# A change to a kernel

A Trainium2 kernel in raw Bass. Each change is traced through the code before it is run; then its result is given, and at the end why.

## The inputs

From the reference program:

~~~python
kernel_name = 'mk_hybrid_d1_jaxref_r8_1a0f43'
~~~

The reference program's inputs, by name, type and shape:

~~~text
L0_attn_a_x: float32 [2, 1024, 256]
L0_attn_a_Wq: float32 [256, 256]
L0_attn_a_Wk: float32 [256, 256]
L0_attn_a_Wv: float32 [256, 256]
L0_attn_a_Wo: float32 [256, 256]
L0_attn_b_attn_norm_w: float32 [256]
L0_attn_b_Wq: float32 [256, 256]
L0_attn_b_Wk: float32 [256, 256]
L0_attn_b_Wv: float32 [256, 256]
L0_attn_b_conv_q: float32 [256, 4]
L0_attn_b_conv_k: float32 [256, 4]
L0_attn_b_conv_v: float32 [256, 4]
L0_attn_b_Wbeta: float32 [32, 256]
L0_attn_b_out_norm_w: float32 [256]
L0_attn_b_Wout: float32 [256, 256]
L0_attn_b_mlp_norm_w: float32 [256]
L0_attn_b_Wgate: float32 [704, 256]
L0_attn_b_Wup: float32 [704, 256]
L0_attn_b_Wdown: float32 [256, 704]
L0_ffn_w_up_q: int32 [1024, 256]
L0_ffn_w_up_scale: float32 [1024, 4]
L0_ffn_b_up: float32 [1024]
L0_ffn_w_up_lora_a: float32 [256, 16]
L0_ffn_w_up_lora_b: float32 [16, 1024]
L0_ffn_w_down_q: int32 [256, 1024]
L0_ffn_w_down_scale: float32 [256, 16]
L0_ffn_b_down: float32 [256]
L0_ffn_w_down_lora_a: float32 [1024, 16]
L0_ffn_w_down_lora_b: float32 [16, 256]
~~~

## The kernel

This version passes the check below. Parts that the changes do not touch are left out, as marked.

~~~python
import concourse.bass as bass
from concourse import mybir
from contextlib import ExitStack
F32 = mybir.dt.float32
BF16 = mybir.dt.bfloat16
I32 = mybir.dt.int32
ACT = mybir.ActivationFunctionType
ALU = mybir.AluOpType
AX = mybir.AxisListType
B, T, D = 2, 1024, 256
H, DK = 32, 8
W = 128
NB = T // W
BT = B * W
KT = D // 128
HH = D // 128
HPH = H // HH
FF = 1024
FT = FF // 128
RANK = 16
QBLK = 64
INTER = 704
IT = (INTER + 127) // 128
TAPS = 4
C = 4
NC_ = W // C
VH = 2
VR = DK // VH
# ... lines 29 to 36 left out
LOG_EXP_SET = "natural_log_exp_and_others"
LN_EPS, RMS_EPS, L2_MIN2 = 1e-5, 1e-6, 1e-24
HALF = FT // 2
SUB = 32
# ... lines 41 to 46 left out
def layer_program(nc, a):
    with ExitStack() as ctx:
        def sb(name, shape, dt=F32):
            return ctx.enter_context(nc.sbuf_tensor(name, shape, dt))
        def sem(name):
            return ctx.enter_context(nc.semaphore(name))
        q_pieces = nc.dram_tensor("q_pieces", (NB, 3, HH, 128, B, W), BF16, kind="Internal").ap()
        k_pieces = nc.dram_tensor("k_pieces", (3, HH, 128, B, W + T), BF16, kind="Internal").ap()
# ... lines 55 to 58 left out
        ident = sb("ident", [128, 128])
        ones = sb("ones", [128, 128])
        head_sum = sb("head_sum", [128, 128])
        to_lanes = sb("to_lanes", [128, B * HH, 128])
        edge_mask_f = sb("edge_mask_f", [128, 2 * SUB])
        tri_mask_f = sb("tri_mask_f", [128, 2 * W])
        identb = sb("identb", [128, 128], BF16)
        edge_mask = sb("edge_mask", [128, 2 * SUB], BF16)
        tri_mask = sb("tri_mask", [128, 2 * W], BF16)
        stack_cols = sb("stack_cols", [128, 2])
        eps = sb("eps", [128, 6])
        wqkv_a = sb("wqkv_a", [128, KT, 3 * D])
        wo_a = sb("wo_a", [128, KT, D])
        wqkv_b = sb("wqkv_b", [128, KT, 3 * D])
        wbeta = sb("wbeta", [128, KT, B, 128])
        wout_b = sb("wout_b", [128, KT, D])
        wgu = sb("wgu", [128, KT, 2 * INTER])
        wdown_b = sb("wdown_b", [128, IT, D])
        norm_w = sb("norm_w", [128, 3, KT])
        conv_w = sb("conv_w", [128, 3, HH, TAPS])
        w_up = sb("w_up", [128, KT, FF])
        w_dn = sb("w_dn", [128, FT, D])
# ... lines 81 to 85 left out
        tok_c = sb("tok_c", [128, B, D])
        feat_c = sb("feat_c", [128, KT, B, W])
# ... lines 88 to 91 left out
        sq = sb("sq", [128, D])
# ... lines 93 to 100 left out
        x2 = sb("x2", [128, B, D])
        z = sb("z", [128, B, D])
        x2_c = sb("x2_c", [128, B, D])
        z_c = sb("z_c", [128, B, D])
        hid = sb("hid", [128, FT, BT])
        hid_c = sb("hid_c", [128, HALF, BT])
        sqk = sb("sqk", [128, 2, HH * BT])
        conv = sb("conv", [128, 3, HH * BT])
        pieces = conv[:].bitcast(BF16).rearrange("p s (a t) -> p (s a) t", a=2).rearrange("p (s j) t -> p s j t", s=2)
        rest = sqk
        x_next = x2
        tok_next = sqk[:, 0].rearrange("p (b d) -> p b d", b=B)
        q_stack = sb("q_stack", [128, 2, HPH, W], BF16)
        k_stack = sb("k_stack", [128, 2, HPH, 2 * W], BF16)
# ... lines 115 to 128 left out
        tm = sb("tm", [128, NC_, C, C])
        mm_ = sb("mm_", [128, C, C, NC_])
        tmp_t = sb("tmp_t", [128, NC_, C])
        k_til = sb("k_til", [128, NC_, C, DK])
        tmp_k = prodk.rearrange("p h b q c -> p (h b q c)")[:, 0:NC_ * C * DK].rearrange("p (c i k) -> p c i k", i=C, k=DK)
        lane_buf = sb("lane_buf", [128, NC_ * VR * C * (DK + 1)])
        first = lane_buf[:].rearrange("p (c v i k) -> p c v i k", v=VR, i=C, k=DK + 1)
        tmp_v = sb("tmp_v", [128, NC_, VR, C])
        u_l = sb("u_l", [128, NC_, VR, C])
        pair_l = u_l[:].rearrange("p c v i -> p (c v i)").rearrange("p (a c) -> p a c", c=NC_)
        state = sb("state", [128, NC_ + 1, VR, DK, C + 1])
        out_terms = lane_buf[:, 0:VR * W // 2 * (DK + C)].rearrange("p (v c i e) -> p v c i e", v=VR, i=C, e=DK + C)
        o_l = k_l[:].rearrange("p k t -> p (k t)")[:, 0:VR * W].rearrange("p (v c i) -> p v c i", v=VR, i=C)
        o_t = q_l[:, 0:DK // 2].rearrange("p k t -> p (k t)").rearrange("p (h b t) -> p h b t", h=HH, b=B)
        o_n = q_l[:, DK // 2:DK].rearrange("p k t -> p (k t)").rearrange("p (h b t) -> p h b t", h=HH, b=B)
        gate = probs[:, 0].rearrange("p (i t) -> p i t", i=2)
# ... lines 145 to 153 stand in the diff
        consts_cast = sem("consts_cast")
        weights_scaled = sem("weights_scaled")
        zeroed = sem("zeroed")
        pad_out = sem("pad_out")
        x_loaded = sem("x_loaded")
        x_used = sem("x_used")
        vstep = sem("vstep")
# ... lines 161 to 175 left out
        rest1 = sem("rest1")
        piece2 = sem("piece2")
        piece3 = sem("piece3")
        v_done = sem("v_done")
# ... lines 180 to 182 left out
        stack_init = sem("stack_init")
# ... lines 184 to 251 left out
        out_stored = sem("out_stored")
        inner = [(i, min(128, INTER - 128 * i)) for i in range(IT)]
        N_UNITS = B * H // 2
        STACK_DMAS = 2 * len(PIECE_PAIRS) + 1
# ... lines 256 to 262 stand in the diff
            (conv_w[:], a["conv_w"]),
            (wqkv_b[:], a["wqkv_b"].rearrange("(k p) n -> p k n", p=128)),
            (wbeta[:], a["wbeta"].rearrange("(k p) b n -> p k b n", p=128)),
            (norm_w[:], a["norm_w"]),
# ... lines 267 to 281 stand in the diff
        def terms_of(engine, cs, steps=range(C)):
            qc = q_l[:].rearrange("p k (c i) -> p i c k", i=C)
            n_c = cs.stop - cs.start
            for i in steps:
                for v in range(VR):
                    engine.tensor_tensor(out_terms[:, v, :, i, 0:DK], state[:, cs, v, :, C], qc[:, i, cs, :], ALU.mult)
                last = engine.tensor_tensor(
                    out_terms[:, :, :, i, DK:DK + C],
                    mm_[:, i, :, cs].rearrange("p j (o c) -> p o c j", o=1).broadcast_to([128, VR, n_c, C]),
                    u_l[:, cs].rearrange("p c v j -> p v c j"), ALU.mult)
# ... lines 292 to 323 stand in the diff
                sp.dma_start(x_next[:], x_v[bass.ds(n, 1)].rearrange("n p b d -> (n p) b d")).then_inc(x_loaded, 16)
            def load_residual(n):
                sp.wait_ge(x_used, n + 1)
                sp.dma_start(x_in[:], x_v[bass.ds(n, 1)].rearrange("n p b d -> (n p) b d")).then_inc(x_again, 16)
            def load_stacks(n, g):
                b, hh = divmod(g, HH)
                sp.dma_start(q_stack[MROW:MROW + 3, g % 2], a["zero_rows"]).then_inc(stacks_in[g % 2], 16)
                for r, (i, j) in enumerate(PIECE_PAIRS):
                    rows = slice(r * DK, (r + 1) * DK)
                    sp.dma_start(q_stack[rows, g % 2], q_pieces[bass.ds(n, 1), i, hh, :, b, :].rearrange(
                        "n (h d) t -> d (n h) t", d=DK)).then_inc(stacks_in[g % 2], 16)
                    sp.dma_start(k_stack[rows, g % 2], k_pieces[j, hh, :, b, bass.ds(n * W, 2 * W)].rearrange(
                        "(h d) t -> d h t", d=DK)).then_inc(stacks_in[g % 2], 16)
            def load_pad(n):
                for ring in range(2):
                    sp.dma_start(k_stack[PADROW:PADROW + 1, ring],
                                 a["pad_row"][:, n * W:(n + 2) * W].rearrange("a (o t) -> a o t", o=1)
                                 .broadcast_to([1, HPH, 2 * W])).then_inc(pad_in, 16)
            def pieces_to_dram(n):
                sp.wait_ge(piece3, n * 2 + 2)
                for p in range(3):
# ... lines 345 to 347 left out
                    for hh in range(HH):
                        sp.dma_start(k_pieces[p, hh, :, :, bass.ds(n * W + W, W)],
                                     pieces[:, 1, p, hh * BT:(hh + 1) * BT].rearrange("p (b t) -> p b t", b=B)
                                     ).then_inc(pieces_out, 16)
            def load_max(n, g):
                sp.wait_ge(m_copied, n * NG + g + 1)
                for j in range(3):
                    sp.dma_start(q_stack[MROW + j:MROW + j + 1, g % 2], m_rows[j * HPH:(j + 1) * HPH, g % 2, :]
# ... lines 356 to 364 left out
            def to_lanes_dma(n, after_c):
                sp.wait_ge(unit_ready, n * 2 + 2)
                sp.wait_ge(silu_ready, n * 3 + 3)
                for s, dst in enumerate((lane_q, lane_k, lane_v)):
                    for hh in range(HH):
                        sp.dma_start(dst[:, hh].rearrange("b p t -> p b t"),
# ... lines 371 to 375 left out
                for src, dst in ((lane_q, q_l), (lane_k, k_l)):
                    sp.dma_start(dst[:].rearrange("p k t -> p (k t)"),
                                 src.rearrange("b hh (h o d) t -> (b hh h) o (d t)", o=1, d=DK)
                                 .broadcast_to([B * H, VH, DK * W])).then_inc(lanes_in, 16)
                sp.dma_start(v_l[:].rearrange("p k t -> p (k t)"),
                             lane_v.rearrange("b hh (h v) t -> (b hh h) (v t)", v=VR)).then_inc(lanes_in, 16)
            def body(t, scan=True, following=True, front=True):
# ... lines 383 to 403 left out
                    load_residual(t + 2)
                if following:
                    to_lanes_dma(n, scan)
                if scan:
# ... lines 408 to 417 stand in the diff
            body(-1, scan=False)
            with sp.Fori(0, NB - 2) as t:
                body(t)
            body(NB - 2, front=False)
            body(NB - 1, following=False, front=False)
            sp.wait_ge(out_stored, 16 * NB + 16)
        @block.gpsimd
        def _(pool):
            pool.memset(q_stack[:], 0.0).then_inc(zeroed, 1)
            pool.memset(v_ext[:], 0.0).then_inc(gstep, 1)
            pool.wait_ge(gstep, 1)
            pool.memset(v_ext[:, :, :, :, DK:DK + 1], 1.0).then_inc(zeroed, 1)
            pool.memset(raw[:], 0.0).then_inc(zeroed, 1)
# ... lines 431 to 437 stand in the diff
                nonlocal steps
                steps += 1
                ins.then_inc(gstep, 1)
                pool.wait_ge(gstep, steps)
            def first_terms(n):
                pool.wait_ge(scanned, n + 1)
                terms_of(pool, slice(0, NC_ // 2)).then_inc(terms_ready, 1)
            def ffn_bias(n):
                pool.wait_ge(x1_ready, n + 1)
                pool.wait_ge(tok_ready, n * 3 + 2)
                for b in range(B):
                    last = pool.tensor_tensor(x1[:, b], x1[:, b], b_dn[:], ALU.add)
                last.then_inc(x1b_ready, 1)
            def residual(n):
                pool.wait_ge(y_ready, n + 1)
                pool.tensor_tensor(x2_c[:], x2_c[:], z_c[:], ALU.add).then_inc(xy_ready, 1)
            def ffn_bias_c(n):
                pool.wait_ge(tok_c_ready, n * 2 + 2)
                for b in range(B):
                    last = pool.tensor_tensor(z_c[:, b], z_c[:, b], b_dn[:], ALU.add)
                last.then_inc(x3b_ready, 1)
            def til(n):
# ... lines 460 to 462 left out
                for j in range(C):
                    for i in range(j, C):
                        dst = first[:, :, :, i, DK] if j == 0 else tmp_v[:, :, :, i]
                        last = pool.tensor_tensor(dst, tm[:, :, i, j:j + 1].broadcast_to([128, NC_, VR]),
                                                  vc[:, :, :, j], ALU.mult)
                    if j:
                        done(last)
                        last = pool.tensor_tensor(first[:, :, :, j:C, DK], first[:, :, :, j:C, DK],
                                                  tmp_v[:, :, :, j:C], ALU.add)
                    done(last)
                pool.nop().then_inc(til_ready, 1)
            def body(t, scan=True, following=True):
# ... lines 475 to 485 left out
                pool.sem_clear(gstep)
            body(-1, scan=False)
            with pool.Fori(0, NB - 2) as t:
                body(t)
            body(NB - 2)
# ... lines 491 to 500 stand in the diff
                steps += 1
                ins.then_inc(astep, 1)
                act.wait_ge(astep, steps)
            def rsqrt(dst, src, tmp, e, scale):
                done(act.activation(tmp, src, ACT.Ln, bias=eps[:, e:e + 1], scale=scale))
                return act.activation(dst, tmp, ACT.Exp, scale=-0.5)
# ... lines 507 to 521 left out
            def hold(n):
                act.wait_ge(z_ready, n + 1)
                act.wait_ge(out_stored, n * 16 + 16)
# ... lines 525 to 532 left out
            def piece_second(n):
                for s in range(2):
                    act.wait_ge(rest1, n * 2 + s + 1)
                    act.copy(pieces[:, s, 1], rest[:, s]).then_inc(piece2, 1)
            def values_out(n):
                act.wait_ge(qkv_done, n * 3 + 3)
                for b in range(B):
                    last = act.copy(v_ext[:, b, 1, :, 0:DK],
                                    bank[2][:, b * D:(b + 1) * D].rearrange("p (h d) -> p h d", d=DK))
                last.then_inc(v_done, 1)
# ... lines 543 to 581 left out
            def ffn(n, lo, hi):
                for i in range(lo, hi):
                    act.wait_ge(hid_done, n * FT + i + 1)
                    act.activation(hid[:, i, :], bank[1 + i % 2][:, 0:BT], ACT.Relu,
                                   bias=b_up[:, i:i + 1]).then_inc(hid_ready, 1)
            def norms_z(n):
# ... lines 588 to 591 left out
                rsqrt(rstd[:], lnv[:], lnt[:], 1, 1.0 / D).then_inc(sq_rstd, 1)
# ... lines 593 to 601 left out
            def silu_twice(n, s):
# ... lines 603 to 605 left out
                if s < 2:
                    act.wait_ge(silu_ready, n * 3 + s + 1)
                    act.activation(sqk[:, s], conv[:, s], ACT.Square).then_inc(sq_ready, 1)
            def l2_norms(n):
                for s in range(2):
# ... lines 611 to 613 left out
                    act.activation(sqk[:, s], sqk[:, s], ACT.Exp, scale=-0.5).then_inc(rn_ready, 1)
# ... lines 615 to 620 left out
            def output_rstd(n):
                act.wait_ge(oss_done, n + 1)
                rsqrt(rs_o[:], bank[6][:, 0:BT], rs_o[:], 1, 1.0 / D).then_inc(ors_ready, 1)
            def y_norm(n):
# ... lines 625 to 627 left out
                rsqrt(rstd_c[:], lnv_c[:], lnt_c[:], 1, 1.0 / D).then_inc(rstd_c_ready, 1)
            def gate_of(n, i):
                m = inner[i][1]
                act.wait_ge(gu_done, n * IT + i + 1)
                if i >= 2:
                    act.wait_ge(act_ready, n * IT + i - 1)
# ... lines 634 to 637 left out
            def ffn_c(n, lo, hi):
                for i in range(lo, hi):
                    act.wait_ge(hid_c_done, n * FT + i + 1)
# ... lines 641 to 644 left out
            def body(t, scan=True, following=True, front=True):
# ... lines 646 to 656 left out
                if following:
                    ffn(n, 2, FT)
# ... lines 659 to 682 left out
                if scan:
                    for i in range(2, IT):
                        gate_of(t, i)
                nc.scalar.preload_act_table_set(LOG_EXP_SET)
# ... lines 687 to 689 left out
                    norm_c(t)
                if following:
                    pairs_out(n)
                if scan:
# ... lines 694 to 708 stand in the diff
                body(t)
            body(NB - 2, front=False)
            body(NB - 1, following=False, front=False)
        AHEAD = 4
# ... lines 713 to 715 left out
        AHEAD = 4
        MAX_AT = [16 + k // PER for k in range(2 * UPG)] + [69 + k // PER for k in range(2 * UPG)]
        PIECES_AT = [(0, 18), (1, 20), (2, 71), (3, 73)]
        OUT_AT, NEXT_AT = (50, 68), (90, 98)
# ... lines 720 to 757 stand in the diff
                steps += 1
                ins.then_inc(vstep, 1)
                return steps
            def done(ins):
                dve.wait_ge(vstep, mark(ins))
            def flat(x):
                return x[:].rearrange("p b d -> p (b d)")
            def variance(src, st, m_v, ready):
                for b in range(B):
                    last = dve.bn_stats(st[:, b], src[:, b])
                done(last)
# ... lines 769 to 771 left out
            def subtract_scale(src, dst, m_v, rs, rs_sem, rs_count):
                dve.wait_ge(rs_sem, rs_count)
                for b in range(B):
                    last = dve.tensor_scalar(dst[:, b], src[:, b], m_v[:, b, 0:1], rs[:, b:b + 1],
                                             ALU.subtract, ALU.mult)
                return last
            def normalise(src, dst, st, m_v, rs, ready, rs_sem, rs_count):
                variance(src, st, m_v, ready)
                return subtract_scale(src, dst, m_v, rs, rs_sem, rs_count)
# ... lines 781 to 785 left out
            def rests_first(n):
                for s in range(2):
                    dve.wait_ge(piece1, n * 2 + s + 1)
                    dve.tensor_tensor(rest[:, s], bank[6 + s][:], pieces[:, s, 0], ALU.subtract).then_inc(rest1, 1)
# ... lines 790 to 799 left out
            def max_piece(n, g, step, before):
                nm = nmx[:, g]
                if step == 0:
                    dve.wait_ge(max_done, n * N_UNITS + (g + 1) * UPG)
                    return mark(dve.tensor_scalar(nm, mx[:, g], -1.0, None, ALU.mult))
                dve.wait_ge(vstep, before)
# ... lines 806 to 813 left out
            def out_scale(n, g):
# ... lines 815 to 818 left out
                dve.tensor_tensor(
                    tok[:, b, hh * 128:(hh + 1) * 128].rearrange("p (h d) -> p h d", d=DK), ov[:, :, 0:DK],
                    rden[:].rearrange("p (h o) -> p h o", o=1).broadcast_to([128, HPH, DK]),
                    ALU.mult).then_inc(o_scaled, 1)
            def first_residual(n):
# ... lines 824 to 826 left out
                dve.nop().then_inc(x1_ready, 1)
                normalise(x1, tok, stats, mv, rstd, vars_ready, rstd_ready, n * 2 + 1).then_inc(tok_ready, 1)
            def second_residual(n, after_c):
# ... lines 830 to 834 left out
                dve.nop().then_inc(x_used, 1)
# ... lines 836 to 843 left out
            def convolve(n, s, front):
# ... lines 845 to 847 left out
                for tap in range(TAPS):
                    for hh in range(HH):
                        src = raw[:, s, hh, :, tap:tap + W]
                        dst = conv[:, s, hh * BT:(hh + 1) * BT].rearrange("p (b t) -> p b t", b=B)
# ... lines 852 to 867 left out
            def units(n):
                for s in range(2):
                    dve.wait_ge(rn_ready, n * 2 + s + 1)
                    dve.tensor_tensor(conv[:, s], conv[:, s], sqk[:, s], ALU.mult).then_inc(unit_ready, 1)
# ... lines 872 to 897 left out
            def inverse_rows(n):
# ... lines 899 to 908 left out
                dve.nop().then_inc(tm_ready, 1)
# ... lines 910 to 939 left out
            def scan(n, lo, hi, following, front):
# ... lines 941 to 944 left out
                for c in range(lo, hi):
# ... lines 946 to 951 left out
                    dve.wait_ge(vstep, at)
# ... lines 953 to 955 left out
                    dve.wait_ge(vstep, at)
# ... lines 957 to 962 left out
                    dve.wait_ge(vstep, at)
# ... lines 964 to 966 left out
                    dve.wait_ge(vstep, at)
                    if (c + 1) * (DK + 1) >= NC_ // 2 * (DK + C) > c * (DK + 1):
                        dve.nop().then_inc(scanned, 1)
# ... lines 970 to 986 left out
            def y_of(n):
                dve.wait_ge(wout_done, n + 1)
                dve.wait_ge(held, n + 1)
                dve.tensor_tensor(flat(z_c), bank[6][:], flat(z_c), ALU.add).then_inc(y_ready, 1)
# ... lines 991 to 996 left out
            def act_of(n, i):
                m = inner[i][1]
                dve.wait_ge(gate_ready, n * IT + i + 1)
                if i == HALF:
                    dve.wait_ge(mlp_half, n + 1)
                dve.tensor_tensor(hid_c[0:m, i % HALF], bank[6 + i % 2][0:m, BT:2 * BT], gate[0:m, i % 2],
                                  ALU.mult).then_inc(act_ready, 1)
# ... lines 1004 to 1018 left out
            def body(t, has_scan=True, following=True, front=True):
# ... lines 1020 to 1032 left out
                if following:
                    out_scale(n, 3)
                    dve.wait_ge(o_scaled, n * 4 + 4)
                    dve.nop().then_inc(tok_ready, 1)
# ... lines 1037 to 1074 left out
                if has_scan:
                    for i in range(HALF, IT):
# ... lines 1077 to 1086 left out
                    inverse_head(n)
                    inverse_rows(n)
                    til_keys(n)
                    scan(n, 0, AHEAD, False, False)
# ... lines 1091 to 1100 stand in the diff
                body(t)
            body(NB - 2, front=False)
# ... lines 1103 to 1121 stand in the diff
                for k in range(KT):
                    for b in range(B):
                        at = (k * B + b) * W
                        last = pe.transpose(dst_bank[:, at:at + W], src[:, b, k * 128:(k + 1) * 128], ident[:])
# ... lines 1126 to 1136 left out
            def to_tokens(dst, src, w, tiles):
                for b in range(B):
                    for k, m in tiles:
                        last = pe.matmul(dst[:, b * D:(b + 1) * D], src[0:m, k, b * W:(b + 1) * W],
                                         w[0:m, k, :], start=(k == 0), stop=(k == tiles[-1][0]))
                return last
            def to_tokens_c(w, tiles, final):
                for b in range(B):
                    for k, m in tiles:
                        last = pe.matmul(bank[4 + b][:, 0:D], hid_c[0:m, k % HALF, b * W:(b + 1) * W],
                                         w[0:m, k, :], start=(k == 0), stop=(k == final))
                return last
            def queries_keys(n, s):
                if s == 0:
                    pe.wait_ge(feat_next, n + 1)
                for hh in range(HH):
                    for k in range(KT):
                        last = pe.matmul(bank[6 + s][:, hh * BT:(hh + 1) * BT],
                                         wqkv_a[:, k, s * D + hh * 128:s * D + (hh + 1) * 128],
                                         fc[:, k], start=(k == 0), stop=(k == KT - 1))
                last.then_inc(qkv_done, 1)
            def values_in(n, b):
                for k in range(KT):
                    last = pe.matmul(bank[2][:, b * D:(b + 1) * D], feat_c[:, k, b, :],
                                     wqkv_a[:, k, 2 * D:3 * D], start=(k == 0), stop=(k == KT - 1))
                if b == B - 1:
                    last.then_inc(qkv_done, 1)
            def scores_max(n, g, lo, hi):
                if lo == 0:
                    pe.wait_ge(stacks_in[g % 2], (n * (NG // 2) + g // 2 + 1) * 16 * STACK_DMAS)
                for v in range(lo, hi):
# ... lines 1168 to 1172 left out
                    for e in range(2):
                        pe.matmul(edges[:, :, e * W:e * W + SUB], identb[:],
                                  edge_mask[:, e * SUB:(e + 1) * SUB].rearrange("p (o s) -> p o s", o=1)
                                  .broadcast_to([128, 2, SUB]), start=(e == 0), stop=False, skip_group_check=True)
                    for hp in range(2):
                        for s in range(W // SUB):
                            last = pe.matmul(pb[s * SUB:(s + 1) * SUB, hp * SPAN:(hp + 1) * SPAN],
                                             q_stack[:, g % 2, 2 * v + hp, s * SUB:(s + 1) * SUB],
# ... lines 1181 to 1183 left out
            def turn_max(n, g):
# ... lines 1185 to 1189 left out
                pe.transpose(bank_b[0:5 * HPH, 0:W], mpieces[:, g].rearrange("p j h -> p (j h)"),
                             identb[:]).then_inc(m_turned, 1)
# ... lines 1192 to 1230 left out
            def attention(n, after_c, front):
                for pair in range(NG // 2):
# ... lines 1233 to 1239 left out
                    if pair == 0:
                        pe.wait_ge(v_done, n + 1)
                        if after_c:
                            pe.wait_ge(out_stored, n * 16)
# ... lines 1244 to 1265 left out
                to_tokens(bank[1], f, wo_a, [(k, 128) for k in range(KT)]).then_inc(wo_done, 1)
                if front:
                    values_in(n + 1, 1)
            def ffn_up(n, lo, hi, front):
                if lo == 0:
                    turn_a(n, 2)
                    pe.wait_ge(x1_ready, n + 1)
                    if front:
                        pe.wait_ge(v_done, n + 2)
                for i in range(lo, hi):
                    if i >= 2:
                        pe.wait_ge(hid_ready, n * FT + i - 1)
# ... lines 1278 to 1281 left out
            def ffn_down(n):
                pe.wait_ge(hid_ready, n * FT + FT)
                to_tokens(bank[3], hid, w_dn, [(k, 128) for k in range(FT)]).then_inc(ffn_done, 1)
# ... lines 1285 to 1298 left out
            def square_sums(n):
                for s in range(2):
                    pe.wait_ge(raw_ready, n * 3 + s + 1)
                    pe.wait_ge(sq_ready, n * 2 + s + 1)
                    pe.matmul(bank[1 + s][:], head_sum[:], sqk[:, s], start=True, stop=True).then_inc(ss_done, 1)
# ... lines 1304 to 1312 left out
            def output_sums(n, front):
                pe.wait_ge(osq_ready, n + 1)
                if front:
                    pe.wait_ge(rest1, n * 2 + 6)
# ... lines 1317 to 1320 left out
            def output_product(n):
                pe.wait_ge(on_ready, n + 1)
                pe.wait_ge(ors_ready, n + 1)
                to_tokens(bank[6], o_n.rearrange("p k b t -> p k (b t)"), wout_b,
                          [(k, 128) for k in range(KT)]).then_inc(wout_done, 1)
            def gate_up(n, i):
# ... lines 1327 to 1330 left out
                if i >= 2:
                    pe.wait_ge(act_ready, n * IT + i - 1)
                for g in range(2):
                    for k in range(KT):
                        last = pe.matmul(bank[6 + i % 2][0:m, g * BT:(g + 1) * BT],
                                         wgu[:, k, g * INTER + 128 * i:g * INTER + 128 * i + m],
                                         fc[:, k], start=(k == 0), stop=(k == KT - 1))
                last.then_inc(gu_done, 1)
            def mlp_down(n, half, following):
                if half == 0:
                    if following:
                        pe.wait_ge(beta_exp, n + 2)
                    pe.wait_ge(act_ready, n * IT + HALF)
                    to_tokens_c(wdown_b, inner[:HALF], IT - 1).then_inc(mlp_half, 1)
                else:
                    pe.wait_ge(act_ready, n * IT + IT)
                    to_tokens_c(wdown_b, inner[HALF:], IT - 1).then_inc(mlp_done, 1)
            def ffn_c_up(n, lo, hi):
                for i in range(lo, hi):
                    if i == 0:
                        pe.wait_ge(feat_c_ready, n * 2 + 2)
                    if i >= 2:
                        pe.wait_ge(hid_c_ready, n * FT + i - 1)
                    for k in range(KT):
                        last = pe.matmul(bank[6 + i % 2][:, 0:BT], w_up[:, k, i * 128:(i + 1) * 128],
                                         fc[:, k], start=(k == 0), stop=(k == KT - 1))
                    last.then_inc(hid_c_done, 1)
            def ffn_c_down(n, half):
                pe.wait_ge(hid_c_ready, n * FT + (half + 1) * HALF)
                to_tokens_c(w_dn, [(k, 128) for k in range(half * HALF, (half + 1) * HALF)], FT - 1
                            ).then_inc((ffn_c_half, ffn_c_done)[half], 1)
            def body(t, scan=True, following=True, front=True):
                n = t + 1
                if following:
                    attention(n, scan, front)
                    ffn_up(n, 0, HALF, front)
                    ffn_up(n, HALF, FT, front)
# ... lines 1368 to 1375 left out
                if scan:
                    turn_c(t, 1)
                    for i in range(IT):
# ... lines 1379 to 1385 left out
                    pairs(n)
                if scan:
                    turn_c(t, 2)
                    ffn_c_up(t, 0, HALF + 2)
# ... lines 1390 to 1400 stand in the diff
            body(NB - 2, front=False)
            body(NB - 1, following=False, front=False)
def kernel(**inputs):
    import numpy as np
# ... lines 1405 to 1410 left out
    rows = lambda v: v.reshape(-1, 128).T
    ar = {
        "x": g[A + "x"],
        "wqkv_a": np.concatenate([g[A + "Wq"].T, g[A + "Wk"].T, g[A + "Wv"].T], axis=1),
        "wo_a": g[A + "Wo"].T,
        "wqkv_b": np.concatenate([g[Bp + "Wq"].T, g[Bp + "Wk"].T, g[Bp + "Wv"].T], axis=1),
        "wout_b": g[Bp + "Wout"].T,
        "wgu": np.concatenate([g[Bp + "Wgate"].T, g[Bp + "Wup"].T], axis=1),
        "wdown_b": g[Bp + "Wdown"].T,
        "norm_w": np.stack([rows(g[Bp + n]) for n in ("attn_norm_w", "out_norm_w", "mlp_norm_w")], axis=1),
        "conv_w": np.stack([g[Bp + n].reshape(HH, 128, TAPS).transpose(1, 0, 2)
                            for n in ("conv_q", "conv_k", "conv_v")], axis=1),
        "q_up": g[Fp + "w_up_q"].T, "s_up": g[Fp + "w_up_scale"].T, "b_up": rows(g[Fp + "b_up"]),
        "lora_a_up": g[Fp + "w_up_lora_a"].T, "lora_b_up": g[Fp + "w_up_lora_b"],
        "q_dn": g[Fp + "w_down_q"].T, "s_dn": g[Fp + "w_down_scale"].T, "b_dn": g[Fp + "b_down"][None],
        "lora_a_dn": g[Fp + "w_down_lora_a"].T, "lora_b_dn": g[Fp + "w_down_lora_b"],
    }
    wb = np.zeros((D, B, B, H, VH), np.float32)
    for b in range(B):
        wb[:, b, b] = g[Bp + "Wbeta"].T[:, :, None]
    ar["wbeta"] = wb.reshape(D, B, B * H * VH)
    p = np.arange(128)
    ar["ident"] = np.eye(128, dtype=np.float32)
    ar["ones"] = np.ones((128, 128), np.float32)
    ar["head_sum"] = (p[:, None] // DK == p[None] // DK).astype(np.float32)
# ... lines 1436 to 1440 left out
    ar["edge_mask"] = np.concatenate([np.where(c32 < q32, -BIG, 0), np.where(c32 > q32, -BIG, 0)], 1).astype(np.float32)
    ar["tri_mask"] = np.concatenate([np.where(p[:, None] < p[None], -BIG, 0),
# ... lines 1443 to 1446 left out
    ar["stack_cols"] = cols
    ar["eps"] = np.tile(np.array([[LN_EPS, RMS_EPS, -L2_MIN2, L2_MIN2, 1, -1]], np.float32), (128, 1))
# ... lines 1449 to 1454 left out
    for name, v in ar.items():
        v = np.ascontiguousarray(v)
        arrays[f"in_{name}"] = v
        aps[name] = nc.dram_tensor(f"in_{name}", v.shape, mybir.dt.from_np(v.dtype), kind="ExternalInput").ap()
    aps["out"] = nc.dram_tensor("out_x", (B, T, D), F32, kind="ExternalOutput").ap()
# ... lines 1460 to 1462 left out
~~~

## The check

Each version is built for the chip and then run in the instruction-level simulator with its race detector on. The run must end, and the outputs must be finite and agree with the reference within bounds. A version can fail by a data race, a semaphore race, a deadlock, NaN or inf, wrong values, a read of memory that it has not written, or a refusal by the build. The simulator fills memory that was never written with NaN and refuses most reads of bytes that still belong to an earlier tile.

## Change 1, to the kernel above

~~~diff
--- before.py
+++ after.py
@@ -145,9 +145,11 @@
         bank = [ctx.enter_context(nc.psum_tensor(f"bank{i}", [128, 512], F32)) for i in range(8)]
         score_bank = (bank[3], bank[4], bank[6])
         bank_b = bank[0][:, :].bitcast(BF16)
+        early_in = sem("early_in")
         consts_in = sem("consts_in")
         weights_in = sem("weights_in")
         quant_in = sem("quant_in")
+        dequantised = sem("dequantised")
         lora_in = sem("lora_in")
         lora_prod = sem("lora_prod")
         lora_added = sem("lora_added")
@@ -256,7 +258,6 @@
         x_v = a["x"].rearrange("b (n p) d -> n p b d", p=W)
         out_v = a["out"].rearrange("b (n p) d -> n p b d", p=W)
         plain = [
-            (wqkv_a[:], a["wqkv_a"].rearrange("(k p) n -> p k n", p=128)),
             (wo_a[:], a["wo_a"].rearrange("(k p) n -> p k n", p=128)),
             (b_up[:], a["b_up"]),
             (b_dn[:], a["b_dn"].broadcast_to([128, D])),
@@ -267,15 +268,18 @@
             (wout_b[:], a["wout_b"].rearrange("(k p) n -> p k n", p=128)),
             (wgu[:], a["wgu"].rearrange("(k p) n -> p k n", p=128)),
         ]
-        consts = [(ident[:], a["ident"]), (ones[:], a["ones"]), (head_sum[:], a["head_sum"]),
+        early = [(ident[:], a["ident"]), (eps[:], a["eps"])]
+        consts = [(ones[:], a["ones"]), (head_sum[:], a["head_sum"]),
                   (to_lanes[:], a["to_lanes"]), (edge_mask_f[:], a["edge_mask"]),
-                  (tri_mask_f[:], a["tri_mask"]), (stack_cols[:], a["stack_cols"]), (eps[:], a["eps"])]
-        q_up = k_stack[:, 0].rearrange("p a b -> p (a b)").bitcast(I32)
-        q_dn = k_stack[:, 1].rearrange("p a b -> p (a b)").bitcast(I32)
+                  (tri_mask_f[:], a["tri_mask"]), (stack_cols[:], a["stack_cols"])]
+        staged = state[:].rearrange("p c v k j -> p (c v k j)").bitcast(I32)
+        q_up = staged[:, 0:KT * FF]
+        q_dn = staged[:, KT * FF:KT * FF + FT * D]
         s_up = lane_buf[:, 0:KT * FF]
         s_dn = lane_buf[:, KT * FF:KT * FF + FT * D]
-        lora_a_up = sqk[0:RANK, 0, 0:D]
-        lora_b_dn = sqk[0:RANK, 0, D:2 * D]
+        small = u_l[:].rearrange("p c v i -> p (c v i)")
+        lora_a_up = small[0:RANK, 0:D]
+        lora_b_dn = small[0:RANK, D:2 * D]
         lora_b_up = hid[0:RANK, 0:4, :].rearrange("p a b -> p (a b)")
         lora_a_dn = hid[0:RANK, 4:8, :].rearrange("p a b -> p (a b)")
         block = ctx.enter_context(nc.Block())
@@ -292,32 +296,6 @@
             return last
         @block.sync
         def _(sp):
-            for dst, src in consts:
-                sp.dma_start(dst, src).then_inc(consts_in, 16)
-            sp.dma_start(q_up.rearrange("p (k n) -> p k n", k=KT),
-                         a["q_up"].rearrange("(k p) n -> p k n", p=128)).then_inc(quant_in, 16)
-            sp.dma_start(q_dn.rearrange("p (k n) -> p k n", k=FT),
-                         a["q_dn"].rearrange("(k p) n -> p k n", p=128)).then_inc(quant_in, 16)
-            for half in range(128 // QBLK):
-                rows = slice(half * QBLK, (half + 1) * QBLK)
-                for k in range(KT):
-                    sp.dma_start(s_up[rows, k * FF:(k + 1) * FF],
-                                 a["s_up"][2 * k + half:2 * k + half + 1, :].broadcast_to([QBLK, FF])
-                                 ).then_inc(quant_in, 16)
-                for k in range(FT):
-                    sp.dma_start(s_dn[rows, k * D:(k + 1) * D],
-                                 a["s_dn"][2 * k + half:2 * k + half + 1, :].broadcast_to([QBLK, D])
-                                 ).then_inc(quant_in, 16)
-            for dst, src in [(lora_a_up, a["lora_a_up"]), (lora_b_dn, a["lora_b_dn"]),
-                             (lora_b_up, a["lora_b_up"]), (lora_a_dn, a["lora_a_dn"])]:
-                sp.dma_start(dst, src).then_inc(lora_in, 16)
-            sp.wait_ge(zeroed, 1)
-            for p in range(3):
-                for hh in range(HH):
-                    sp.dma_start(k_pieces[p, hh, :, :, 0:W],
-                                 q_stack[:, 0, 0:B, :]).then_inc(pad_out, 16)
-            sp.wait_ge(pad_out, 16 * 3 * HH)
-            sp.wait_ge(stack_init, 2)
             def load_x(n, after_c):
                 if after_c:
                     sp.wait_ge(held, n - 1)
@@ -408,10 +386,25 @@
                     sp.wait_ge(out_ready, t + 1)
                     sp.dma_start(out_v[bass.ds(t, 1)].rearrange("n p b d -> (n p) b d"), z_c[:]
                                  ).then_inc(out_stored, 16)
+            for dst, src in early:
+                sp.dma_start(dst, src).then_inc(early_in, 16)
             load_x(0, False)
+            for dst, src in consts:
+                sp.dma_start(dst, src).then_inc(consts_in, 16)
+            sp.wait_ge(zeroed, 1)
+            for p in range(3):
+                for hh in range(HH):
+                    sp.dma_start(k_pieces[p, hh, :, :, 0:W],
+                                 q_stack[:, 0, 0:B, :]).then_inc(pad_out, 16)
+            for dst, src in plain:
+                sp.dma_start(dst, src).then_inc(weights_in, 16)
+            for i, m in inner:
+                sp.dma_start(wdown_b[0:m, i, :], a["wdown_b"][128 * i:128 * i + m, :]).then_inc(weights_in, 16)
             load_residual(0)
             pieces_to_dram(0)
             sp.wait_ge(pieces_out, 144)
+            sp.wait_ge(pad_out, 16 * 3 * HH)
+            sp.wait_ge(stack_init, 2)
             for g in range(2):
                 load_stacks(0, g)
             load_pad(0)
@@ -431,7 +424,7 @@
             pool.memset(mpieces[:], 0.0).then_inc(zeroed, 1)
             pool.memset(tm[:], 0.0).then_inc(zeroed, 1)
             pool.memset(mm_[:], 0.0).then_inc(zeroed, 1)
-            pool.memset(state[:], 0.0).then_inc(zeroed, 1)
+            pool.memset(state[:, NC_], 0.0).then_inc(zeroed, 1)
             pool.sem_clear(gstep)
             steps = 0
             def done(ins):
@@ -491,10 +484,21 @@
             body(NB - 1, following=False)
         @block.scalar
         def _(act):
-            for dst, src in plain:
-                act.dma_start(dst, src).then_inc(weights_in, 16)
-            for i, m in inner:
-                act.dma_start(wdown_b[0:m, i, :], a["wdown_b"][128 * i:128 * i + m, :]).then_inc(weights_in, 16)
+            nc.scalar.preload_act_table_set(LOG_EXP_SET)
+            act.dma_start(wqkv_a[:], a["wqkv_a"].rearrange("(k p) n -> p k n", p=128)).then_inc(early_in, 16)
+            act.dma_start(q_up.rearrange("p (k n) -> p k n", k=KT),
+                          a["q_up"].rearrange("(k p) n -> p k n", p=128)).then_inc(quant_in, 16)
+            act.dma_start(q_dn.rearrange("p (k n) -> p k n", k=FT),
+                          a["q_dn"].rearrange("(k p) n -> p k n", p=128)).then_inc(quant_in, 16)
+            for half in range(128 // QBLK):
+                rows = slice(half * QBLK, (half + 1) * QBLK)
+                for scales, name, tiles in ((s_up, "s_up", KT), (s_dn, "s_dn", FT)):
+                    src = a[name].rearrange("(k h) n -> h k n", h=128 // QBLK)[half:half + 1]
+                    act.dma_start(scales[rows].rearrange("p (k n) -> p k n", k=tiles),
+                                  src.broadcast_to([QBLK, tiles, src.shape[2]])).then_inc(quant_in, 16)
+            for dst, src in [(lora_a_up, a["lora_a_up"]), (lora_b_dn, a["lora_b_dn"]),
+                             (lora_b_up, a["lora_b_up"]), (lora_a_dn, a["lora_a_dn"])]:
+                act.dma_start(dst, src).then_inc(lora_in, 16)
             steps = 0
             def done(ins):
                 nonlocal steps
@@ -694,15 +698,15 @@
                     turn_c(t, 2)
                     ffn_c(t, 0, FT)
                 act.sem_clear(astep)
-            act.wait_ge(consts_in, 16 * len(consts))
-            act.wait_ge(weights_in, 16 * (len(plain) + IT))
-            nc.scalar.preload_act_table_set(LOG_EXP_SET)
+            act.wait_ge(early_in, 16 * (len(early) + 1))
             norm_next(0)
             turn_next(0)
             piece_first(0, 0, False)
             piece_first(0, 1, False)
+            act.wait_ge(zeroed, 7)
             values_out(0)
             piece_second(0)
+            act.wait_ge(weights_in, 16 * (len(plain) + IT))
             act.sem_clear(astep)
             body(-1, scan=False)
             with act.Fori(0, NB - 2) as t:
@@ -720,38 +724,6 @@
         CUTS = (26, 30, NC_)
         @block.vector
         def _(dve):
-            dve.wait_ge(consts_in, 16 * len(consts))
-            dve.tensor_copy(identb[:], ident[:])
-            dve.tensor_copy(edge_mask[:], edge_mask_f[:])
-            dve.tensor_copy(tri_mask[:], tri_mask_f[:]).then_inc(consts_cast, 1)
-            dve.wait_ge(quant_in, 16 * (2 + 2 * (KT + FT)))
-            dve.scalar_tensor_tensor(out=w_up[:].rearrange("p k n -> p (k n)"), in0=q_up, scalar=-7.5,
-                                     in1=s_up, op0=ALU.add, op1=ALU.mult)
-            dve.scalar_tensor_tensor(out=w_dn[:].rearrange("p k n -> p (k n)"), in0=q_dn, scalar=-7.5,
-                                     in1=s_dn, op0=ALU.add, op1=ALU.mult).then_inc(vstep, 1)
-            dve.wait_ge(vstep, 1)
-            dve.wait_ge(lora_prod, 1)
-            for k in range(KT):
-                for c in range(2):
-                    w = w_up[:, k, c * 512:(c + 1) * 512]
-                    dve.tensor_tensor(w, w, bank[2 * k + c][:], ALU.add)
-            for k in range(FT // 2):
-                w = w_dn[:, 2 * k:2 * k + 2, :].rearrange("p a n -> p (a n)")
-                dve.tensor_tensor(w, w, bank[4 + k][:], ALU.add).then_inc(lora_added, 1)
-            dve.wait_ge(weights_in, 16 * (len(plain) + IT))
-            for k in range(KT):
-                for w, i in ((wqkv_b[:, k], 0), (wbeta[:, k], 0), (wout_b[:, k], 1), (wgu[:, k], 2)):
-                    last = dve.tensor_scalar(w, w, norm_w[:, i, k:k + 1], None, ALU.mult)
-            last.then_inc(weights_scaled, 1)
-            dve.wait_ge(zeroed, 7)
-            dve.wait_ge(pad_out, 16 * 3 * HH)
-            dve.tensor_scalar(q_stack[:], q_stack[:], stack_cols[:, 0:1], None, ALU.add).then_inc(stack_init, 1)
-            dve.memset(k_stack[:], 0.0).then_inc(vstep, 1)
-            dve.wait_ge(vstep, 2)
-            dve.tensor_scalar(k_stack[:], k_stack[:], stack_cols[:, 1:2], None, ALU.add).then_inc(stack_init, 1)
-            dve.sem_clear(vstep)
-            dve.nop().then_inc(x_used, 1)
-            dve.nop().then_inc(out_stored, 16)
             steps = 0
             def mark(ins):
                 nonlocal steps
@@ -1091,10 +1063,42 @@
                 if has_scan:
                     result(t)
                 dve.sem_clear(vstep)
+            dve.nop().then_inc(x_used, 1)
+            dve.nop().then_inc(out_stored, 16)
+            dve.wait_ge(early_in, 16 * (len(early) + 1))
             norm_next_vars(0)
             norm_next_apply(0)
+            dve.wait_ge(zeroed, 7)
+            dve.wait_ge(consts_in, 16 * len(consts))
+            dve.wait_ge(pad_out, 16 * 3 * HH)
+            dve.tensor_scalar(q_stack[:], q_stack[:], stack_cols[:, 0:1], None, ALU.add).then_inc(stack_init, 1)
+            done(dve.memset(k_stack[:], 0.0))
+            dve.tensor_scalar(k_stack[:], k_stack[:], stack_cols[:, 1:2], None, ALU.add).then_inc(stack_init, 1)
             rests_first(0)
             rests_second(0)
+            dve.wait_ge(consts_in, 16 * len(consts))
+            dve.tensor_copy(identb[:], ident[:])
+            dve.tensor_copy(edge_mask[:], edge_mask_f[:])
+            dve.tensor_copy(tri_mask[:], tri_mask_f[:]).then_inc(consts_cast, 1)
+            dve.wait_ge(quant_in, 16 * (2 + 2 * (KT + FT)))
+            dve.scalar_tensor_tensor(out=w_up[:].rearrange("p k n -> p (k n)"), in0=q_up, scalar=-7.5,
+                                     in1=s_up, op0=ALU.add, op1=ALU.mult)
+            dve.scalar_tensor_tensor(out=w_dn[:].rearrange("p k n -> p (k n)"), in0=q_dn, scalar=-7.5,
+                                     in1=s_dn, op0=ALU.add, op1=ALU.mult).then_inc(dequantised, 1)
+            dve.wait_ge(dequantised, 1)
+            dve.wait_ge(lora_prod, 1)
+            for k in range(KT):
+                for c in range(2):
+                    w = w_up[:, k, c * 512:(c + 1) * 512]
+                    dve.tensor_tensor(w, w, bank[2 * k + c][:], ALU.add)
+            for k in range(FT // 2):
+                w = w_dn[:, 2 * k:2 * k + 2, :].rearrange("p a n -> p (a n)")
+                dve.tensor_tensor(w, w, bank[4 + k][:], ALU.add).then_inc(lora_added, 1)
+            dve.wait_ge(weights_in, 16 * (len(plain) + IT))
+            for k in range(KT):
+                for w, i in ((wqkv_b[:, k], 0), (wbeta[:, k], 0), (wout_b[:, k], 1), (wgu[:, k], 2)):
+                    last = dve.tensor_scalar(w, w, norm_w[:, i, k:k + 1], None, ALU.mult)
+            last.then_inc(weights_scaled, 1)
             dve.sem_clear(vstep)
             body(-1, has_scan=False)
             with dve.Fori(0, NB - 2) as t:
@@ -1103,19 +1107,6 @@
             body(NB - 1, following=False, front=False)
         @block.tensor
         def _(pe):
-            pe.wait_ge(lora_in, 64)
-            for k in range(KT):
-                for c in range(2):
-                    pe.matmul(bank[2 * k + c][:], lora_a_up[:, k * 128:(k + 1) * 128],
-                              lora_b_up[:, c * 512:(c + 1) * 512], start=True, stop=True)
-            for k in range(FT):
-                last = pe.matmul(bank[4 + k // 2][:, (k % 2) * D:(k % 2 + 1) * D],
-                                 lora_a_dn[:, k * 128:(k + 1) * 128], lora_b_dn, start=True, stop=True)
-            last.then_inc(lora_prod, 1)
-            pe.wait_ge(lora_added, FT // 2)
-            pe.wait_ge(weights_scaled, 1)
-            pe.wait_ge(consts_cast, 1)
-            pe.wait_ge(stack_init, 2)
             f = feat[:].rearrange("p k b t -> p k (b t)")
             fc = feat_c[:].rearrange("p k b t -> p k (b t)")
             def turn(src, dst_bank):
@@ -1390,11 +1381,27 @@
                     ffn_c_down(t, 0)
                     ffn_c_up(t, HALF + 2, FT)
                     ffn_c_down(t, 1)
+            pe.wait_ge(early_in, 16 * (len(early) + 1))
             turn_next(0)
             queries_keys(0, 0)
             queries_keys(0, 1)
             values_in(0, 0)
             values_in(0, 1)
+            pe.wait_ge(rest1, 2)
+            pe.wait_ge(v_done, 1)
+            pe.wait_ge(lora_in, 64)
+            for k in range(KT):
+                for c in range(2):
+                    pe.matmul(bank[2 * k + c][:], lora_a_up[:, k * 128:(k + 1) * 128],
+                              lora_b_up[:, c * 512:(c + 1) * 512], start=True, stop=True)
+            for k in range(FT):
+                last = pe.matmul(bank[4 + k // 2][:, (k % 2) * D:(k % 2 + 1) * D],
+                                 lora_a_dn[:, k * 128:(k + 1) * 128], lora_b_dn, start=True, stop=True)
+            last.then_inc(lora_prod, 1)
+            pe.wait_ge(lora_added, FT // 2)
+            pe.wait_ge(weights_scaled, 1)
+            pe.wait_ge(consts_cast, 1)
+            pe.wait_ge(stack_init, 2)
             body(-1, scan=False)
             with pe.Fori(0, NB - 2) as t:
                 body(t)
~~~

### Trace

1. The hunks, in order.
- Semaphores `early_in` and `dequantised` are added.
- `plain` loses `wqkv_a`. `early` takes `ident` and `eps` out of `consts`.
- `q_up` and `q_dn` move from `k_stack` into `state`. `lora_a_up` and `lora_b_dn` move from `sqk` into `u_l`.
- SP's opening block goes. Its constants, pad and plain weights reappear after `load_x(0, False)`, and its quantised and LoRA loads move to the scalar queue.
- The Pool memset of `state` shrinks to `state[:, NC_]`.
- The scalar engine preloads its table first, then issues `wqkv_a`, quant and LoRA DMAs. It waits on `early_in`, later on `zeroed` and `weights_in`.
- The vector prologue (stack init, casts, dequantisation, LoRA add, weight scaling) moves behind `norm_next_apply(0)`, part of it behind `rests_second(0)`.
- The tensor engine's LoRA matmuls move behind `values_in(0, 1)`, with waits on `rest1` and `v_done`.

2. Do the new staging areas fit? `state` holds (32+1)·4·8·5 = 5280 elements per partition, and `q_up` plus `q_dn` take 2048 + 2048 = 4096. `state[:, NC_]` starts at 32·160 = 5120, so Pool's memset and the two DMAs are disjoint. `lane_buf` holds 32·4·4·9 = 4608 against 4096 used. `small` is 32·4·4 = 512 wide, exactly `2 * D`. All are in bounds. Whether the scan reads `state` elsewhere before writing it rests on left-out lines.

3. Is `early_in` counted correctly? `for dst, src in early` gives two DMAs on SP and `wqkv_a` gives one on the scalar queue, so 3·16 = 48. The waits are `16 * (len(early) + 1)` = 48 on the scalar, vector and tensor engines. Each needs the full count, which the Trainium skill's DMA page gives as the only value meaning that all data has landed. `ident`, `eps` and `wqkv_a` are covered.

4. Are the other moved loads counted? `consts` is now six entries, and the waits use `len(consts)`. `plain` is one shorter, and the waits use `len(plain) + IT` with `IT` DMAs in the `inner` loop. LoRA still has four DMAs, 64, matching `pe.wait_ge(lora_in, 64)`. Those agree with their waits.

5. Is `quant_in` counted correctly? The scalar queue issues `q_up` (16) and `q_dn` (32). The outer loop is `for half in range(128 // QBLK)`, which is 128 // 64 = 2 trips. The inner loop is over `((s_up, "s_up", KT), (s_dn, "s_dn", FT))`, which is two trips, each one `dma_start(...).then_inc(quant_in, 16)`.
- half 0: `s_up` brings 48, `s_dn` brings 64.
- half 1: `s_up` brings 80, `s_dn` brings 96.

The total is 6·16 = 96. The removed SP code had a `for k in range(KT)` and a `for k in range(FT)` loop per half: 2 + 2·(2 + 8) = 22 DMAs, or 352.

6. Which count does the vector engine wait for? The moved line still reads `dve.wait_ge(quant_in, 16 * (2 + 2 * (KT + FT)))`. With `KT` = 256 // 128 = 2 and `FT` = 1024 // 128 = 8 that is 16·22 = 352. No other printed line increments `quant_in`; every other use was in the deleted SP block. The value stops at 96, so the wait is never met.

7. Is the merged DMA itself legal in shape? `a["s_up"]` has KT·2 = 4 rows, so `"(k h) n -> h k n"` with h = 2 gives [2, 2, 1024]. The slice is [1, 2, 1024], broadcast to [64, 2, 1024]. Row 2k + half lands in column block k as before. The destination `scales[rows]` is [64, 2048] split by k. For `s_dn` the shapes are 16 rows, [64, 8, 256]. The values would be the same; only the number of DMAs changed, one per half and tensor in place of `tiles` of them.

8. Does execution get as far as that wait? The vector engine runs the two nops, then `early_in`, then `norm_next_vars(0)` on x from `load_x(0)`. `zeroed` reaches 7 from Pool's seven memsets, and `pad_out` reaches 96 once SP has passed `zeroed` ≥ 1. The stack init sets `stack_init` to 2. The tensor engine passes `early_in`, turns, and issues queries, keys and values. The scalar engine passes `piece_first`, then `zeroed`, `values_out(0)` and `piece_second(0)` on `rest1`. `rests_first` and `rests_second` follow on the vector engine, then the casts, then the wait for 352. No printed line creates an earlier cycle.

9. What else stops with it? The tensor engine issues the LoRA matmuls and raises `lora_prod`, then stands at `pe.wait_ge(lora_added, FT // 2)`, which needs 4 from vector instructions after the blocked wait. The scalar engine, Pool and SP then starve in `body(-1)`. Nothing outside the vector queue can raise `quant_in`.

10. Could a race be met first? The LoRA matmuls write all eight banks. Banks 6 and 7 were read by `piece_first` and `rests_first`; `pe.wait_ge(rest1, 2)` covers the second, and `rest1` follows `piece1`. Bank 2 was read by `values_out`, closed by `v_done`. The bank of `turn_next` is closed by `feat_next` as far as the printed lines show. `sqk`, now `tok_next` and `rest` early, no longer holds LoRA data. `v_ext` is written by the scalar engine after `act.wait_ge(zeroed, 7)`. `q_stack` is altered after `pad_out` 96, and `load_stacks` follows `stack_init` 2. The pad and piece writes to `k_pieces` touch columns 0:W and W onward, and both are waited on. None of these opens a race.

11. Does the vector `vstep` use stay sound? `steps = 0` now precedes the prologue, `done(dve.memset(k_stack[:], 0.0))` waits on its own mark, and `dequantised` replaces the raw `vstep` increment. The later `sem_clear(vstep)` is never reached.

12. Weighing: one fault, certain on every schedule. `quant_in` can reach only 96 while the vector engine waits for 352, after which the tensor engine waits on `lora_added` and the rest follows. The forecast is that the simulator stops with the engines waiting for ever.

Verdict before the run: it deadlocks (chance of passing: 2 in 100).

### Result

The version deadlocked.

~~~text
DeadlockException: Deadlock detected!
simulate(): machine quiescent with 19 timeline(s) still parked — deadlock:
  core 0 I-128: parked on SemWait { wait: SyncWait { sync_type: semaphore, id: 144, ant_name: Some("m_copied"), wait_mode: sem_ge_imm, wait_value: Some(1), wait_reg: None }, receive_overhead_ns: 0 }
  core 0 I-1749: parked on SemWait { wait: SyncWait { sync_type: semaphore, id: 103, ant_name: Some("quant_in"), wait_mode: sem_ge_imm, wait_value: Some(352), wait_reg: None }, receive_overhead_ns: 7 }
  core 0 I-3836: parked on SemWait { wait: SyncWait { sync_type: semaphore, id: 107, ant_name: Some("lora_added"), wait_mode: sem_ge_imm, wait_value: Some(4), wait_reg: None }, receive_overhead_ns: 12 }
  core 0 I-599: parked on SemWait { wait: SyncWait { sync_type: semaphore, id: 154, ant_name: Some("x1_ready"), wait_mode: sem_ge_imm, wait_value: Some(1), wait_reg: None }, receive_overhead_ns: 8 }
  core 0 I-820: parked on SemWait { wait: SyncWait { sync_type: semaphore, id: 143, ant_name: Some("m_turned"), wait_mode: sem_ge_imm, wait_value: Some(1), wait_reg: None }, receive_overhead_ns: 8 }
[cut]
~~~

## Trying a fix

Steps 5 and 6 found this. The message's `quant_in` wait for 352 is the vector engine's, against a reachable 96; its `lora_added` wait for 4 is the tensor engine's, starved behind it. The wait must count two quantised loads plus two scale loads per half.

~~~diff
--- before.py
+++ after.py
@@ -1081,5 +1081,5 @@
             dve.tensor_copy(edge_mask[:], edge_mask_f[:])
             dve.tensor_copy(tri_mask[:], tri_mask_f[:]).then_inc(consts_cast, 1)
-            dve.wait_ge(quant_in, 16 * (2 + 2 * (KT + FT)))
+            dve.wait_ge(quant_in, 16 * (2 + 2 * (128 // QBLK)))
             dve.scalar_tensor_tensor(out=w_up[:].rearrange("p k n -> p (k n)"), in0=q_up, scalar=-7.5,
                                      in1=s_up, op0=ALU.add, op1=ALU.mult)
~~~

`128 // QBLK` is 2, so the wait becomes 16 * 6 = 96, the full total of all six DMAs; nothing staged is read early. The merged loads stay. The risk is a second fault behind the old stop: left-out lines may use `state` or a bank before its new staging is finished with. The printed banks, counts and staging ranges agree, so passing is likely. Chance of passing: 90 in 100.

The patched version passed the check.

The run confirms the repair: with the wait at 96 the check ends clean, so no second fault in staging, banks or order showed behind the old stop. It was not run on a chip. The patch cures the fault; dequantisation still waits for all six loads, and the merged loads, the new staging and the later prologue all stay. No other printed wait needed mending.

## Why change 1 failed

The rule is arithmetic from the code: a wait for at least a count can be met only if the increments issued reach it, here sixteen for each DMA. Before the change, 22 DMAs matched the same expression, which is what kept the line sound. The Trainium skill's DMA page adds that only the full count shows landed data. A chip would hang too (not run), since no instruction can supply the missing 256.

The trace in hindsight. Steps 5 and 6 decided it, and they hold.

Step 9 is false in "Nothing outside the vector queue can raise `quant_in`": the six DMAs on the scalar queue raise it, and no printed vector instruction does. The conclusion stands, because those six are used up at 96.

Step 8 is false in "Pool's seven memsets": eight memsets are printed there, seven of which increment `zeroed`.

Step 1 is false where it counts the plain weights among the contents of SP's opening block: the removed lines show them issued as `act.dma_start` on the scalar queue, and the change moves them to SP. The counts do not depend on it.

Steps 2 and 10 left part to unprinted lines (the scan's use of `state`, the bank of `turn_next`). The patched version keeps that staging and order, so the simulator accepts them.

To carry over. When a change merges or splits the DMAs that feed a semaphore, recount the issued DMAs times 16 against every wait on it, including a wait that was moved but not edited.
